# A change to a kernel

A Trainium2 kernel in Tile for eight cores. Each change is traced through the code before it is run; then its result is given, and at the end why.

## The inputs

From the reference program:

~~~python
kernel_name = 'mk_seq_postln_d1_jaxref_r4_9d5e8f'
~~~

The reference program's inputs, by name, type and shape, before any split over the cores:

~~~text
L0_attn_hidden_states: bfloat16 [1, 2048, 512]
L0_attn_Wq: bfloat16 [512, 2048]
L0_attn_bq: bfloat16 [2048]
L0_attn_Wcmp: bfloat16 [512, 1]
L0_attn_bcmp: bfloat16 [1]
L0_attn_Wk: bfloat16 [512, 128]
L0_attn_bk: bfloat16 [128]
L0_attn_Wv: bfloat16 [512, 128]
L0_attn_bv: bfloat16 [128]
L0_attn_Wlk: bfloat16 [512, 2048]
L0_attn_blk: bfloat16 [2048]
L0_attn_Wlv: bfloat16 [512, 2048]
L0_attn_blv: bfloat16 [2048]
L0_attn_qn_w: bfloat16 [128]
L0_attn_kn_w: bfloat16 [128]
L0_attn_Wo: bfloat16 [2048, 512]
L0_attn_bo: bfloat16 [512]
L0_ffn_gate_w: bfloat16 [16, 512]
L0_ffn_expert_bias: bfloat16 [16]
L0_ffn_w1: bfloat16 [16, 512, 352]
L0_ffn_w2: bfloat16 [16, 352, 512]
L0_ffn_w3: bfloat16 [16, 512, 352]
L0_ffn_sw1: bfloat16 [512, 704]
L0_ffn_sw2: bfloat16 [704, 512]
L0_ffn_sw3: bfloat16 [512, 704]
~~~

## The kernel

This version passes the check below.

~~~python
from concourse import mybir
import concourse.bass as bass
import numpy as np
import ml_dtypes
A = mybir.AluOpType
ACT = mybir.ActivationFunctionType
X = mybir.AxisListType.X
BF = mybir.dt.bfloat16
F = mybir.dt.float32
ALL = ("core_a", "core_b", "hbm")
RG = [list(range(8))]
NEG = -1e30
NT = 16
NA = 6
def input_shard_spec():
    col = (None, ALL)
    return {
        "L0_attn_Wq": col,
        "L0_attn_Wlk": col,
        "L0_attn_Wlv": col,
        "L0_attn_bq": (ALL,),
        "L0_attn_blk": (ALL,),
        "L0_attn_blv": (ALL,),
    }
def _tables():
    half = 32
    inv = 1.0 / 10000.0 ** (np.arange(half, dtype=np.float32) * np.float32(2.0 / 64))
    inv = inv.astype(np.float32)
    def cs(pos):
        ang = pos.astype(np.float32)[..., None] * inv
        c, s = np.cos(ang), np.sin(ang)
        cc = np.concatenate([c, c], -1)
        ss = np.concatenate([s, -s], -1)
        return cc, ss
    p = np.arange(128)[:, None]
    cc, ss = cs(np.arange(NT)[None, :] * 128 + p)
    ce, se = cs((np.arange(4)[None, :] * 128 + p + 1) * 4 - 1)
    return cc, ss, ce, se
def kernel(tc, ins, outs):
    nc = tc.nc
    out = outs[0][:]
    bf = ml_dtypes.bfloat16
    g = {k[3:]: v[:] for k, v in ins.items()}
    x = g["attn_hidden_states"][0]
    def inline(a, name):
        return nc.inline_tensor(np.ascontiguousarray(a), name=name)
    ccn, ssn, cen, sen = _tables()
    q_ = np.arange(128)[:, None]
    k_ = np.arange(128)[None, :]
    mprev = np.where(k_ >= q_, 0.0, NEG)
    mcur = np.where(k_ <= q_, 0.0, NEG)
    cmask = np.where(np.arange(32)[None, :] * 4 + 3 <= q_, 0.0, NEG)
    bmask = (q_ // 4 == np.arange(32)[None, :]).astype(np.float32)
    e0 = np.zeros((128, 128)); e0[0] = 1.0
    ident = np.eye(128)
    cb = np.concatenate([ident, 0.5 * ident, e0, mprev, mcur, cmask, bmask], 1).astype(bf)
    cb_d = inline(cb, "cb")
    tabd = inline(np.stack([ccn, ssn], 2).astype(np.float32), "tab")
    tabed = inline(np.stack([cen, sen], 2).astype(np.float32), "tabe")
    idf_d = inline(np.eye(128, dtype=np.float32), "idf")
    pid = nc.sync.partition_id()
    tt, ts = nc.vector.tensor_tensor, nc.vector.tensor_scalar
    def collective(o, i, **kw):
        with tc.collective(replica_groups=RG, shared_outs=[o], sems=1) as cc:
            (r,) = cc.sems
            n = cc.remote_dma_broadcast_einops(o, i, remote_sem=r, **kw)
            cc.wait_inc(r, n, acquire=[o])
    with (
        tc.sbuf_pool(name="keep", bufs=1) as K,
        tc.sbuf_pool(name="kwk", bufs=2) as KW,
        tc.tile_pool(name="dr", bufs=1, space=bass.MemoryType.DRAM) as DR,
        tc.psum_pool(name="ps", bufs=1) as PS,
    ):
        def pR(shape, dt=F):
            return PS.tile(shape, dt, tag="R", bufs=3, name="pR")
        def pS(shape, dt=F):
            return PS.tile(shape, dt, tag="S", bufs=2, name="pS")
        def pQ(shape, dt=F):
            return PS.tile(shape, dt, tag="Q", bufs=1, name="pQ")
        def pX(shape, dt=F):
            return PS.tile(shape, dt, tag="X", bufs=1, name="pX")
        def pL(shape, dt=F):
            return PS.tile(shape, dt, tag="L", bufs=1, name="pL")
        cbt = K.tile([128, cb.shape[1]], BF, name="cbt")
        ide, idh, e0t = cbt[:, 0:128], cbt[:, 128:256], cbt[:, 256:384]
        mloc, cmk, bmk = cbt[:, 384:640], cbt[:, 640:672], cbt[:, 672:704]
        idf = K.tile([128, 128], F, name="idf")
        mhalf = K.tile([128, 4], F, name="mhalf")
        wo = K.tile([128, 16, 512], BF, name="wo")
        w1a = K.tile([128, 4, 2816], BF, name="w1a")
        w3a = K.tile([128, 4, 2816], BF, name="w3a")
        w2a = K.tile([128, NA, 512], BF, name="w2a")
        s1 = K.tile([128, 4, 704], BF, name="s1")
        s3 = K.tile([128, 4, 704], BF, name="s3")
        s2 = K.tile([128, 6, 512], BF, name="s2")
        rctx = [K.tile([128, 8, 256], BF, name=f"rctx{r}") for r in range(2)]
        xres = K.tile([128, 2, 512], BF, name="xres")
        bot = K.tile([128, 512], BF, name="bot")
        gw = K.tile([16, 512], BF, name="gw")
        gwT = K.tile([128, 4, 16], F, name="gwT")
        eb = K.tile([128, 16], BF, name="eb")
        x1, x1T, cwb = [], [], []
        def post_tiles(P, r):
            x1.append(P.tile([128, 512], F, name=f"x1_{r}"))
            x1T.append(P.tile([128, 4, 128], BF, name=f"x1T{r}"))
            cwb.append(P.tile([128, 16, 128], BF, name=f"cwb{r}"))
        post_tiles(K, 0)
        cwd = [DR.tile([16, 128], BF, name=f"cwd{r}") for r in range(2)]
        w2v = g["ffn_w2"].rearrange("e h d -> (e h) d").rearrange("(k p) d -> p k d", p=128)
        def ln_stats(s):
            st6 = KW.tile([128, 6], F, tag="st6", name="st6")
            mv = KW.tile([128, 2], F, tag="mv", name="mv")
            rs = KW.tile([128, 1], F, tag="rs", name="rs")
            nc.vector.bn_stats(out=st6[:], in_=s)
            nc.vector.bn_aggr(out=mv[:], in_=st6[:])
            ts(out=rs[:], in0=mv[:, 1:2], scalar1=1e-5, scalar2=None, op0=A.add)
            nc.gpsimd.tensor_tensor(out=rs[:], in0=rs[:], in1=mhalf[:, 0:1], op=A.pow)
            return mv, rs
        def ln_apply(o, s, mv, rs):
            ts(out=o, in0=s, scalar1=mv[:, 0:1], scalar2=rs[:], op0=A.subtract, op1=A.mult)
        def post(r):
            pP = pQ
            p = (pQ if r else pX)([128, 512])
            for R_ in range(8):
                for h in range(2):
                    nc.tensor.matmul(p[:], lhsT=rctx[r][:, R_, 128 * h:128 * h + 128], rhs=wo[:, 2 * R_ + h], start=(R_ == 0 and h == 0), stop=False)
                if R_ in (2, 5):
                    yield
            nc.tensor.matmul(p[:], lhsT=e0t, rhs=bot[:], start=False, stop=True)
            if r == 0:
                yield
            sres = KW.tile([128, 512], F, tag="sres", bufs=1, name="sres")
            tt(out=sres[:], in0=p[:], in1=xres[:, r], op=A.add)
            mv, rs = ln_stats(sres[:])
            yield
            ln_apply(x1[r][:], sres[:], mv, rs)
            yield
            pt = pP([128, 4, 128])
            for k in range(4):
                nc.tensor.transpose(pt[:, k], x1[r][:, 128 * k:128 * k + 128], idf[:])
            x1Tf = KW.tile([128, 4, 128], F, tag="x1Tf", bufs=1, name="x1Tf")
            nc.scalar.copy(out=x1T[r][:], in_=pt[:])
            nc.vector.tensor_copy(out=x1Tf[:], in_=pt[:])
            yield
            pg = pP([128, 16])
            for k in range(4):
                nc.tensor.matmul(pg[:], lhsT=x1Tf[:, k], rhs=gwT[:, k], start=(k == 0), stop=(k == 3))
            sc = KW.tile([128, 16], F, tag="sc", name="sc")
            nc.scalar.activation(out=sc[:], in_=pg[:], func=ACT.Tanh, scale=0.5)
            yield
            ts(out=sc[:], in0=sc[:], scalar1=0.5, scalar2=0.5, op0=A.mult, op1=A.add)
            sb = KW.tile([128, 16], F, tag="sb", name="sb")
            tt(out=sb[:], in0=sc[:], in1=eb[:], op=A.add)
            gp = KW.tile([128, 8], F, tag="gp", name="gp")
            nc.vector.memset(gp[:], NEG)
            nc.vector.reduce_max(out=gp[:, 0:4], in_=sb[:].rearrange("p (a b) -> p a b", b=4), axis=X)
            t8 = KW.tile([128, 8], F, tag="t8", name="t8")
            nc.vector.max(out=t8[:], in_=gp[:])
            gm = KW.tile([128, 4], F, tag="gm", name="gm")
            ts(out=gm[:], in0=gp[:, 0:4], scalar1=t8[:, 1:2], scalar2=None, op0=A.is_ge)
            ts(out=gm[:], in0=gm[:], scalar1=1e30, scalar2=NEG, op0=A.mult, op1=A.add)
            sb4 = sb[:].rearrange("p (a b) -> p a b", b=4)
            tt(out=sb4, in0=sb4, in1=gm[:].unsqueeze(2).to_broadcast([128, 4, 4]), op=A.add)
            t82 = KW.tile([128, 8], F, tag="t82", name="t82")
            nc.vector.max(out=t82[:], in_=sb[:])
            den = KW.tile([128, 1], F, tag="den", name="den")
            cw = KW.tile([128, 16], F, tag="cw", name="cw")
            nc.vector.scalar_tensor_tensor(out=cw[:], in0=sb[:], scalar=t82[:, 3:4], in1=sc[:], op0=A.is_ge, op1=A.mult, accum_out=den[:])
            nc.vector.reciprocal(out=den[:], in_=den[:])
            ts(out=cw[:], in0=cw[:], scalar1=den[:], scalar2=None, op0=A.mult)
            yield
            pcw = pP([16, 128])
            nc.tensor.transpose(pcw[:], cw[:], idf[:])
            cwT = KW.tile([16, 128], BF, tag="cwT", name="cwT")
            nc.vector.tensor_copy(out=cwT[:], in_=pcw[:])
            nc.sync.dma_start(out=cwd[r][:], in_=cwT[:])
            nc.sync.dma_start(out=cwb[r][:], in_=cwd[r][:].partition_broadcast(128))
        tiles = [("s", j, 64 if j == 5 else 128) for j in range(6)] + [("e", j, 128) for j in range(44)]
        shared_b = [tiles[0:4], tiles[4:6]]
        expert_b = [tiles[6 + 4 * i:10 + 4 * i] for i in range(11)]
        late = {}
        def cw_regions(j0, n):
            res = []
            for j in range(j0, j0 + n):
                a = 128 * j
                while a < 128 * j + 128:
                    e = a // 352
                    b = min(352 * (e + 1), 128 * j + 128)
                    if a == 128 * j and b == a + 128 and res and res[-1][2] == e and res[-1][1] == (0, 128) and res[-1][0][1] == j - j0:
                        res[-1][0][1] += 1
                    else:
                        lo_, hi_ = a - 128 * j, b - 128 * j
                        for c0_, c1_ in ([(32, 64), (64, 128)] if lo_ == 32 else [(lo_, hi_)]):
                            res.append(([j - j0, j - j0 + 1], (c0_, c1_), e))
                    a = b
            return res
        w2x = []
        def w2t(j):
            if j < NA:
                return w2a[:, j]
            if j < NA + 20:
                return w2x[(j - NA) // 4][:, (j - NA) % 4]
            return late["w2b"][:, j - NA - 20]
        def load_w2x(tag):
            a = NA + 4 * len(w2x)
            w2x.append(K.tile([128, 4, 512], BF, tag=tag, bufs=3 if tag == "xT" else 2, name="w2x"))
            nc.sync.dma_start(out=w2x[-1][:], in_=w2v[:, a:a + 4])
        def ffn(r, batches):
            py = pL([128, 512])
            pend = None
            def second(bt, hh, first, last):
                for i, (kd, j, m) in enumerate(bt):
                    w = s2[0:m, j] if kd == "s" else w2t(j)
                    nc.tensor.matmul(py[:], lhsT=hh[0:m, i], rhs=w, start=(first and i == 0), stop=(last and i == len(bt) - 1))
            for bi, bt in enumerate(batches):
                n = len(bt)
                pa, pb = pS([128, 4, 128]), pR([128, 4, 128])
                for i, (kd, j, m) in enumerate(bt):
                    wa, wb, off = (s1, s3, 0) if kd == "s" else (w1a, w3a, 0) if j < 22 else (late["w1b"], late["w3b"], 22)
                    c0 = 128 * (j - off)
                    for w, pp in ((wa, pa), (wb, pb)):
                        for k in range(4):
                            nc.tensor.matmul(pp[0:m, i], lhsT=w[:, k, c0:c0 + m], rhs=x1T[r][:, k], start=(k == 0), stop=(k == 3))
                sa = KW.tile([128, 4, 128], BF, tag="sa", name="sa")
                hh = KW.tile([128, 4, 128], BF, tag="hh", bufs=3, name="hh")
                regs = [(slice(0, 128), slice(0, n))] if bt[-1][2] == 128 else [(slice(0, 128), slice(0, n - 1)), (slice(0, 64), slice(n - 1, n))]
                for a, b in regs:
                    nc.scalar.activation(out=sa[a, b], in_=pa[a, b], func=ACT.Silu)
                    tt(out=hh[a, b], in0=pb[a, b], in1=sa[a, b], op=A.mult)
                if bt[0][0] == "e":
                    for (ta, tb), (pa_, pb_), e in cw_regions(bt[0][1], n):
                        v = hh[pa_:pb_, ta:tb]
                        tt(out=v, in0=v, in1=cwb[r][pa_:pb_, e].unsqueeze(1).to_broadcast([pb_ - pa_, tb - ta, 128]), op=A.mult)
                if pend is not None:
                    second(*pend, first=(bi == 1), last=False)
                pend = (bt, hh)
                yield
            second(*pend, first=False, last=True)
            s = KW.tile([128, 512], F, tag="sres", bufs=1, name="sres")
            tt(out=s[:], in0=py[:], in1=x1[r][:], op=A.add)
            mv, rs = ln_stats(s[:])
            for i in range(2):
                ln_apply(late["yo"][r][:, i], s[:, 256 * i:256 * i + 256], mv, rs)
        with (
            tc.sbuf_pool(name="att", bufs=1) as T,
            tc.sbuf_pool(name="wk", bufs=2) as W,
        ):
            wqkv = T.tile([128, 4, 768], BF, name="wqkv")
            wkv = T.tile([128, 4, 256], BF, name="wkv")
            wc = T.tile([128, 4, 1], BF, name="wc")
            brow = T.tile([128, 768 + 256], BF, name="brow")
            wn = T.tile([128, 2, 128], BF, name="wn")
            wn2 = T.tile([128, 2, 128], F, name="wn2")
            ckT = T.tile([128, 512], BF, name="ckT")
            cv = T.tile([128, 4, 128], BF, name="cv")
            ctxT = [T.tile([128, 8, 256], BF, name=f"ctxT{r}") for r in range(2)]
            psp_bufs = [T.tile([128, 2, 512], BF, name=f"psp{i}") for i in range(2)]
            xv = x.rearrange("(t p) d -> p t d", p=128)
            xn, tabs, ft = [None] * 4, [None] * 4, [None] * NT
            def load_chunk(c):
                s4 = slice(4 * c, 4 * c + 4)
                xn[c] = K.tile([128, 4, 512], BF, tag="xn", bufs=2, name="xn")
                nc.sync.dma_start(out=xn[c][:], in_=xv[:, s4])
            def load_tab(c):
                tabs[c] = W.tile([128, 4, 2, 64], F, tag="tab", bufs=2, name="tab")
                nc.sync.dma_start(out=tabs[c][:], in_=tabd[:][:, 4 * c:4 * c + 4])
            nc.vector.memset(mhalf[:], -0.5)
            nc.gpsimd.memset(brow[:], 0.0)
            nc.scalar.dma_start(out=cbt[:], in_=cb_d[:])
            load_chunk(0)
            for i, w, q in ((0, "Wq", nc.sync), (1, "Wlk", nc.scalar), (2, "Wlv", nc.sync)):
                q.dma_start(out=wqkv[:, :, 256 * i:256 * i + 256], in_=g["attn_" + w].rearrange("(k p) d -> p k d", p=128))
            nc.scalar.dma_start(out=wc[:], in_=g["attn_Wcmp"].rearrange("(k p) o -> p k o", p=128))
            nc.scalar.dma_start(out=idf[:], in_=idf_d[:])
            nc.scalar.dma_start(out=wn[:, 0], in_=g["attn_qn_w"].partition_broadcast(128))
            nc.scalar.dma_start(out=wn[:, 1], in_=g["attn_kn_w"].partition_broadcast(128))
            for i, n in enumerate(("bq", "blk", "blv")):
                nc.sync.dma_start(out=brow[0:1, 256 * i:256 * i + 256], in_=g["attn_" + n].unsqueeze(0))
            load_tab(0)
            for i, n in enumerate(("k", "v")):
                nc.sync.dma_start(out=wkv[:, :, 128 * i:128 * i + 128], in_=g["attn_W" + n].rearrange("(k p) d -> p k d", p=128))
            for i, n in enumerate(("k", "v")):
                nc.sync.dma_start(out=brow[0:1, 768 + 128 * i:768 + 128 * i + 128], in_=g["attn_b" + n].unsqueeze(0))
            tabe = T.tile([128, 4, 2, 64], F, name="tabe")
            nc.sync.dma_start(out=tabe[:], in_=tabed[:])
            load_chunk(1)
            load_tab(1)
            nc.gpsimd.memset(bot[:], 0.0)
            nc.gpsimd.tensor_copy(out=wn2[:, 0], in_=wn[:, 0])
            nc.gpsimd.tensor_scalar(out=wn2[:, 1], in0=wn[:, 1], scalar1=128 ** 0.5, scalar2=None, op0=A.mult)
            def fold(t):
                c, tl = t // 4, t % 4
                ft[t] = W.tile([128, 2, 2, 64], F, tag="ft", bufs=3, name="ft")
                nc.gpsimd.tensor_tensor(out=ft[t][:], in0=tabs[c][:, tl].unsqueeze(1).to_broadcast([128, 2, 2, 64]), in1=wn2[:, :, 0:64].unsqueeze(2).to_broadcast([128, 2, 2, 64]), op=A.mult)
            xT = [None] * 4
            def load_late(i):
                if i == 0:
                    nc.sync.dma_start(out=bot[0:1, :], in_=g["attn_bo"].unsqueeze(0))
                    nc.sync.dma_start(out=eb[:], in_=g["ffn_expert_bias"].partition_broadcast(128))
                    nc.sync.dma_start(out=gw[:], in_=g["ffn_gate_w"])
                    nc.sync.dma_start(out=wo[:], in_=g["attn_Wo"].rearrange("(k p) d -> p k d", p=128))
                    nc.sync.dma_start(out=xres[:, 0], in_=x[bass.ds(pid * 128, 128), :])
                    nc.sync.dma_start(out=xres[:, 1], in_=x[bass.ds(pid * 128 + 1024, 128), :])
                elif i == 1:
                    nc.sync.dma_start(out=s1[:], in_=g["ffn_sw1"].rearrange("(k p) h -> p k h", p=128))
                    nc.sync.dma_start(out=s3[:], in_=g["ffn_sw3"].rearrange("(k p) h -> p k h", p=128))
                    nc.sync.dma_start(out=s2[:, 0:5], in_=g["ffn_sw2"][0:640].rearrange("(k p) d -> p k d", p=128))
                    nc.sync.dma_start(out=s2[0:64, 5], in_=g["ffn_sw2"][640:704])
                    for e in range(8):
                        for d, s in ((w1a, "ffn_w1"), (w3a, "ffn_w3")):
                            nc.sync.dma_start(out=d[:, :, 352 * e:352 * e + 352], in_=g[s][e].rearrange("(k p) h -> p k h", p=128))
                    nc.sync.dma_start(out=w2a[:], in_=w2v[:, 0:NA])
            def chunk(c):
                xT[c] = K.tile([128, 4, 512], BF, tag="xT", bufs=3, name="xT")
                for t in range(4):
                    p = (pR if c < 2 else pX)([128, 4, 128], BF)
                    for k in range(4):
                        nc.tensor.transpose(p[:, k], xn[c][:, t, 128 * k:128 * k + 128], ide)
                    o = xT[c][:, :, 128 * t:128 * t + 128]
                    if c == 0 or t % 2 == 0:
                        nc.vector.tensor_copy(out=o, in_=p[:])
                    else:
                        nc.scalar.copy(out=o, in_=p[:])
                    yield
            def compress(c):
                pl = pX([128, 4])
                for t in range(4):
                    for k in range(4):
                        nc.tensor.matmul(pl[:, t:t + 1], lhsT=xT[c][:, k, 128 * t:128 * t + 128], rhs=wc[:, k, :], start=(k == 0), stop=(k == 3))
                L = W.tile([128, 4], F, tag="L", name="L")
                nc.vector.tensor_copy(out=L[:], in_=pl[:])
                yield
                plt = pX([4, 128])
                nc.tensor.transpose(plt[:], L[:], idf[:])
                LT = W.tile([4, 32, 4], F, tag="LT", name="LT")
                mg = W.tile([4, 32], F, tag="mg", name="mg")
                v = plt[:].rearrange("p (a b) -> p a b", b=4)
                nc.vector.reduce_max(out=mg[:], in_=v, axis=X)
                tt(out=LT[:], in0=v, in1=mg[:].unsqueeze(2).to_broadcast([4, 32, 4]), op=A.subtract)
                nc.scalar.activation(out=LT[:], in_=LT[:], func=ACT.Exp)
                yield
                nc.vector.reduce_sum(out=mg[:], in_=LT[:], axis=X)
                nc.vector.reciprocal(out=mg[:], in_=mg[:])
                tt(out=LT[:], in0=LT[:], in1=mg[:].unsqueeze(2).to_broadcast([4, 32, 4]), op=A.mult)
                yield
                pw = pX([128, 4])
                nc.tensor.transpose(pw[:], LT[:].rearrange("p a b -> p (a b)"), idf[0:4, 0:4])
                wt = W.tile([128, 4], F, tag="wt", name="wt")
                nc.vector.tensor_copy(out=wt[:], in_=pw[:])
                Ws = W.tile([128, 4, 32], BF, tag="Ws", name="Ws")
                tt(out=Ws[:], in0=bmk.unsqueeze(1).to_broadcast([128, 4, 32]), in1=wt[:].unsqueeze(2).to_broadcast([128, 4, 32]), op=A.mult)
                yield
                ET = W.tile([128, 4, 128], BF, tag="ET", name="ET")
                pe = pX([128, 4, 128])
                for k in range(4):
                    for t in range(4):
                        nc.tensor.matmul(pe[:, k, 32 * t:32 * t + 32], lhsT=xn[c][:, t, 128 * k:128 * k + 128], rhs=Ws[:, t, :], start=True, stop=True)
                nc.scalar.copy(out=ET[:], in_=pe[:])
                yield
                p = pX([128, 256])
                for k in range(4):
                    nc.tensor.matmul(p[:], lhsT=ET[:, k], rhs=wkv[:, k, :], start=(k == 0), stop=False)
                nc.tensor.matmul(p[:], lhsT=e0t, rhs=brow[:, 768:1024], start=False, stop=True)
                sE = W.tile([128, 1], F, tag="sE", name="sE")
                j = W.tile([128, 128], BF, tag="junk", name="junk")
                nc.scalar.activation(out=j[:], in_=p[:, 0:128], func=ACT.Square, accum_out=sE[:])
                nc.scalar.copy(out=cv[:, c], in_=p[:, 128:256])
                AE = W.tile([128, 2, 64], F, tag="AE", name="AE")
                AEb = W.tile([128, 128], BF, tag="AEb", name="AEb")
                if c == 0:
                    tt(out=tabe[:], in0=tabe[:], in1=wn2[:, 1, 0:64].unsqueeze(1).unsqueeze(1).to_broadcast([128, 4, 2, 64]), op=A.mult)
                tt(out=AE[:], in0=p[:, 0:64].unsqueeze(1).to_broadcast([128, 2, 64]), in1=tabe[:, c], op=A.mult)
                tt(out=AEb[:, 0:32], in0=AE[:, 0, 0:32], in1=AE[:, 1, 32:64], op=A.add)
                tt(out=AEb[:, 32:64], in0=AE[:, 0, 32:64], in1=AE[:, 1, 0:32], op=A.add)
                tt(out=AEb[:, 64:128], in0=p[:, 64:128], in1=wn2[:, 1, 64:128], op=A.mult)
                nc.gpsimd.tensor_scalar(out=sE[:], in0=sE[:], scalar1=128e-6, scalar2=None, op0=A.add)
                nc.gpsimd.tensor_tensor(out=sE[:], in0=sE[:], in1=mhalf[:, 0:1], op=A.pow)
                dgE = W.tile([128, 128], BF, tag="dgE", name="dgE")
                nc.gpsimd.tensor_tensor(out=dgE[:], in0=ide, in1=sE[:].to_broadcast([128, 128]), op=A.mult)
                yield
                p2 = pX([128, 128])
                nc.tensor.matmul(p2[:], lhsT=AEb[:], rhs=dgE[:], start=True, stop=True)
                nc.scalar.copy(out=ckT[:, 128 * c:128 * c + 128], in_=p2[:])
            def gate_t():
                p = pR([128, 4, 16], BF)
                for k in range(4):
                    nc.tensor.transpose(p[:, k], gw[:, 128 * k:128 * k + 128], cbt[0:16, 0:16])
                nc.vector.tensor_copy(out=gwT[:], in_=p[:])
                yield
            qk = [None] * NT
            vv = [None] * NT
            st_ = {}
            def prepA(t):
                c, tl = t // 4, t % 4
                tk = slice(128 * tl, 128 * tl + 128)
                pq = pQ([128, 4, 128])
                for k in range(4):
                    nc.tensor.matmul(pq[:], lhsT=xT[c][:, k, tk], rhs=wqkv[:, k, 0:512], start=(k == 0), stop=False)
                nc.tensor.matmul(pq[:], lhsT=e0t, rhs=brow[:, 0:512], start=False, stop=True)
                pv = pL([128, 2, 128])
                for k in range(4):
                    nc.tensor.matmul(pv[:], lhsT=xT[c][:, k, tk], rhs=wqkv[:, k, 512:768], start=(k == 0), stop=False)
                nc.tensor.matmul(pv[:], lhsT=e0t, rhs=brow[:, 512:768], start=False, stop=True)
                vv[t] = W.tile([128, 2, 128], BF, tag="vv", bufs=7, name="vv")
                nc.scalar.copy(out=vv[t][:], in_=pv[:])
                st_["A", t] = (pq, pv)
            def square(t):
                pq, pv = st_["A", t]
                ss = W.tile([128, 4], F, tag="ss", bufs=2, name="ss")
                for i in range(4):
                    j = W.tile([128, 128], BF, tag="junk", name="junk")
                    nc.scalar.activation(out=j[:], in_=pq[:, i], func=ACT.Square, accum_out=ss[:, i:i + 1])
                st_["Q", t] = ss
            def rinv(t):
                ss = st_.pop(("Q", t))
                rr = W.tile([128, 4], F, tag="rr", name="rr")
                nc.gpsimd.tensor_scalar(out=rr[:], in0=ss[:], scalar1=128e-6, scalar2=None, op0=A.add)
                nc.gpsimd.tensor_tensor(out=rr[:], in0=rr[:], in1=mhalf[:], op=A.pow)
                st_["I", t] = rr
            def dgm(t):
                rr = st_.pop(("I", t))
                dg = W.tile([128, 4, 128], BF, tag="dg", bufs=3, name="dg")
                (nc.vector if t < 2 else nc.gpsimd).tensor_tensor(out=dg[:], in0=ide.unsqueeze(1).to_broadcast([128, 4, 128]), in1=rr[:].unsqueeze(2).to_broadcast([128, 4, 128]), op=A.mult)
                st_["D", t] = dg
            def rope(t):
                pq, _ = st_.pop(("A", t))
                Aq = W.tile([128, 4, 2, 64], F, tag="Aq", name="Aq")
                Ab = W.tile([128, 4, 128], BF, tag="Ab", bufs=3, name="Ab")
                P4 = pq[:].rearrange("p (a b) d -> p a b d", a=2)
                Ab4 = Ab[:].rearrange("p (a b) d -> p a b d", a=2)
                for a in range(2):
                    tt(out=Aq[:, 2 * a:2 * a + 2], in0=P4[:, a, :, 0:64].unsqueeze(2).to_broadcast([128, 2, 2, 64]), in1=ft[t][:, a].unsqueeze(1).to_broadcast([128, 2, 2, 64]), op=A.mult)
                tt(out=Ab4[:, :, :, 64:128], in0=P4[:, :, :, 64:128], in1=wn2[:, :, 64:128].unsqueeze(2).to_broadcast([128, 2, 2, 64]), op=A.mult)
                eng = nc.vector if t < 2 else nc.gpsimd
                eng.tensor_tensor(out=Ab[:, :, 0:32], in0=Aq[:, :, 0, 0:32], in1=Aq[:, :, 1, 32:64], op=A.add)
                eng.tensor_tensor(out=Ab[:, :, 32:64], in0=Aq[:, :, 0, 32:64], in1=Aq[:, :, 1, 0:32], op=A.add)
                st_["B", t] = Ab
            def prepB(t):
                Ab, dg = st_.pop(("B", t)), st_.pop(("D", t))
                pt = pR([128, 4, 128])
                for i in range(4):
                    nc.tensor.matmul(pt[:, i], lhsT=Ab[:, i], rhs=dg[:, i], start=True, stop=True)
                qk[t] = W.tile([128, 4, 128], BF, tag="qk", bufs=4, name="qk")
                nc.scalar.copy(out=qk[t][:], in_=pt[:])
            def score(t):
                Wd = 32 * (t + 1)
                lo = 0 if t > 0 else 1
                st = W.tile([128, 4], F, tag="st", bufs=3, name="st")
                psl = pL([128, 2, 256])
                for h in range(2):
                    nc.tensor.matmul(psl[:, h, 128 * lo:256], lhsT=ide, rhs=mloc[:, 128 * lo:256], start=True, stop=False)
                    if t > 0:
                        nc.tensor.matmul(psl[:, h, 0:128], lhsT=qk[t][:, h], rhs=qk[t - 1][:, 2 + h], start=False, stop=False)
                    nc.tensor.matmul(psl[:, h, 128:256], lhsT=qk[t][:, h], rhs=qk[t][:, 2 + h], start=False, stop=True)
                nml = W.tile([128, 2], F, tag="nml", name="nml")
                nc.vector.reduce_max(out=nml[:], in_=psl[:, :, 128 * lo:256], axis=X, negate=True)
                if Wd <= 256:
                    ps_ = pS([128, 2, 256])
                    pss = [ps_[:, h, 0:Wd] for h in range(2)]
                else:
                    pss = [pS([128, 512])[:, 0:Wd] for h in range(2)]
                for h in range(2):
                    nc.tensor.matmul(pss[h], lhsT=qk[t][:, h], rhs=ckT[:, 0:Wd], start=True, stop=False)
                    nc.tensor.matmul(pss[h][:, Wd - 32:Wd], lhsT=ide, rhs=cmk, start=False, stop=True)
                Pl = W.tile([128, 2, 256], BF, tag="Pl", name="Pl")
                for h in range(2):
                    nc.scalar.activation(out=Pl[:, h, 128 * lo:256], in_=psl[:, h, 128 * lo:256], func=ACT.Exp, bias=nml[:, h:h + 1], accum_out=st[:, h:h + 1])
                tv = W.tile([128, 2, 8], F, tag="tv", name="tv")
                nms = W.tile([128, 2], F, tag="nms", name="nms")
                for h in range(2):
                    nc.vector.max(out=tv[:, h], in_=pss[h])
                ts(out=nms[:], in0=tv[:, :, 0], scalar1=-1e29, scalar2=-1.0, op0=A.max, op1=A.mult)
                es = W.tile([128, 2, 512], BF, tag="es", bufs=1, name="es")
                st_["S", t] = (st, pss, tv, nms, es, Pl)
            def exps(t):
                st, pss, tv, nms, es, Pl = st_["S", t]
                Wd = 32 * (t + 1)
                for h in range(2):
                    nc.scalar.activation(out=es[:, h, 0:Wd], in_=pss[h], func=ACT.Exp, bias=nms[:, h:h + 1])
            def select(t):
                st, pss, tv, nms, es, Pl = st_.pop(("S", t))
                Wd = 32 * (t + 1)
                Ps = psp_bufs[t % 2]
                for h in range(2):
                    nc.vector.scalar_tensor_tensor(out=Ps[:, h, 0:Wd], in0=pss[h], scalar=tv[:, h, 7:8], in1=es[:, h, 0:Wd], op0=A.is_ge, op1=A.mult, accum_out=st[:, 2 + h:3 + h])
                ts(out=st[:], in0=st[:], scalar1=1e-9, scalar2=None, op0=A.max)
                rc = W.tile([128, 4], F, tag="rc", name="rc")
                nc.vector.reciprocal(out=rc[:], in_=st[:])
                dg = W.tile([128, 4, 128], BF, tag="dga", name="dga")
                nc.gpsimd.tensor_tensor(out=dg[:], in0=idh.unsqueeze(1).to_broadcast([128, 4, 128]), in1=rc[:].unsqueeze(2).to_broadcast([128, 4, 128]), op=A.mult)
                st_["P", t] = (Pl, Ps, dg)
            def trans(t):
                Pl, Ps, dg = st_.pop(("P", t))
                nb = (32 * (t + 1) + 127) // 128
                lo = 0 if t > 0 else 1
                ptl = pR([128, 2, 2, 128])
                for h in range(2):
                    for b in range(lo, 2):
                        nc.tensor.matmul(ptl[:, h, b], lhsT=Pl[:, h, 128 * b:128 * b + 128], rhs=dg[:, h], start=True, stop=True)
                if nb <= 2:
                    p_ = pR([128, 2, 2, 128])
                    pts = [p_[:, 0], p_[:, 1]]
                else:
                    p_ = None
                    pts = [pR([128, 4, 128]) for h in range(2)]
                for h in range(2):
                    for b in range(nb):
                        nc.tensor.matmul(pts[h][:, b], lhsT=Ps[:, h, 128 * b:128 * b + 128], rhs=dg[:, 2 + h], start=True, stop=True)
                st_["C", t] = (ptl, p_, pts)
            def tcopy(t, part):
                nb = (32 * (t + 1) + 127) // 128
                lo = 0 if t > 0 else 1
                if part == 0:
                    ptl, p_, pts = st_["C", t]
                    PTl = W.tile([128, 2, 2, 128], BF, tag="PTl", bufs=1, name="PTl")
                    PTs = W.tile([128, 2, 4, 128], BF, tag="PTs", bufs=1, name="PTs")
                    nc.scalar.copy(out=PTl[:, :, lo:2], in_=ptl[:, :, lo:2])
                    if nb > 2:
                        nc.scalar.copy(out=PTs[:, 1, 0:nb], in_=pts[1][:, 0:nb])
                    st_["T", t] = (PTl, PTs)
                else:
                    ptl, p_, pts = st_.pop(("C", t))
                    PTl, PTs = st_["T", t]
                    if nb <= 2:
                        nc.vector.tensor_copy(out=PTs[:, :, 0:nb], in_=p_[:, :, 0:nb])
                    else:
                        nc.vector.tensor_copy(out=PTs[:, 0, 0:nb], in_=pts[0][:, 0:nb])
            def pv_(t):
                PTl, PTs = st_.pop(("T", t))
                nb = (32 * (t + 1) + 127) // 128
                lo = 0 if t > 0 else 1
                pc = pR([128, 2, 128])
                for h in range(2):
                    ops = [(vv[t - 1 + b][:, h], PTl[:, h, b]) for b in range(lo, 2)]
                    ops += [(cv[:, b], PTs[:, h, b]) for b in range(nb)]
                    for i, (l, r) in enumerate(ops):
                        nc.tensor.matmul(pc[:, h], lhsT=l, rhs=r, start=(i == 0), stop=(i == len(ops) - 1))
                nc.scalar.copy(out=ctxT[t // 8][:, t % 8], in_=pc[:].rearrange("p a b -> p (a b)"))
            po0 = post(0)
            f0 = ffn(0, shared_b + expert_b)
            calls = {(8, "B"): [gate_t()]}
            def at(gen, *keys):
                for k in keys:
                    calls.setdefault(k, []).append(gen)
            ch = [chunk(c) for c in range(4)]
            com = [compress(c) for c in range(4)]
            at(com[1], (-1, "A"), (-1, "C"), (0, "A"), (0, "C"), (1, "A"), (2, "A"))
            at(ch[2], (0, "B"), (0, "C"), (1, "B"), (1, "C"))
            at(com[2], (2, "A"), (3, "A"), (3, "C"), (4, "A"), (4, "C"), (5, "A"), (6, "A"))
            at(ch[3], (2, "B"), (2, "C"), (3, "B"), (3, "C"))
            at(com[3], (4, "A"), (5, "A"), (5, "C"), (6, "A"), (6, "C"), (7, "A"), (8, "A"))
            at(po0, (10, "B"), (11, "B"), (12, "A"), (12, "C"), (13, "A"), (13, "C"), (14, "A"), (15, "S"), (15, "C"))
            at(f0, (15, "A"), (16, "S"), (16, "C"))
            def run(s, k):
                for g_ in calls.get((s, k), ()):
                    next(g_, None)
            def ok(t):
                return 0 <= t < NT
            with tc.manual_schedule(engines={mybir.EngineType.PE, mybir.EngineType.Activation, mybir.EngineType.DVE, mybir.EngineType.Pool}):
                for _ in ch[0]:
                    pass
                for _ in range(3):
                    next(com[0])
                fold(0)
                prepA(0)
                next(com[0])
                square(0)
                next(com[0])
                rinv(0)
                rope(0)
                dgm(0)
                next(com[0])
                for _ in ch[1]:
                    pass
                fold(1)
                prepA(1)
                prepB(0)
                square(1)
                next(com[0], None)
                load_chunk(2)
                rinv(1)
                rope(1)
                dgm(1)
                fold(2)
                prepA(2)
                square(2)
                next(com[1])
                for b in psp_bufs:
                    nc.gpsimd.memset(b[:], 0.0)
                for s in range(-1, NT + 1):
                    if s in (0, 4):
                        load_tab(s // 4 + 2)
                    if s == 1:
                        load_chunk(3)
                    if s in (1, 3):
                        load_late(s // 2)
                    if s in (5, 7):
                        load_w2x("xn")
                    if s in (6, 9, 12):
                        load_w2x("xT")
                    if s == 9:
                        collective(rctx[0][:], ctxT[0][:], rearrange="R P S F -> S P R F")
                    if ok(s + 3):
                        rinv(s + 3)
                        rope(s + 3)
                        dgm(s + 3)
                    if ok(s - 1):
                        tcopy(s - 1, 0)
                        if s == 16:
                            tcopy(s - 1, 1)
                    if ok(s + 1):
                        score(s + 1)
                        exps(s + 1)
                    if ok(s - 1) and s < 16:
                        tcopy(s - 1, 1)
                    run(s, "S")
                    run(s, "A")
                    if ok(s + 2):
                        prepB(s + 2)
                    if ok(s + 4):
                        fold(s + 4)
                        prepA(s + 4)
                    run(s, "B")
                    if ok(s - 1):
                        pv_(s - 1)
                    if ok(s + 4):
                        square(s + 4)
                    if ok(s + 1):
                        select(s + 1)
                    if ok(s):
                        trans(s)
                    run(s, "C")
                collective(rctx[1][:], ctxT[1][:], rearrange="R P S F -> S P R F")
        with (
            tc.sbuf_pool(name="ffn", bufs=1) as T,
        ):
            post_tiles(T, 1)
            w2b = T.tile([128, 24 - NA, 512], BF, name="w2b")
            w1b = T.tile([128, 4, 2816], BF, name="w1b")
            w3b = T.tile([128, 4, 2816], BF, name="w3b")
            og = [wo[:, 8 * r:8 * r + 8, :].rearrange("p (h c) (b d) -> p h (c b) d", h=2, b=2) for r in range(2)]
            yo = [T.tile([128, 2, 256], BF, name=f"yo{r}") for r in range(2)]
            def lw2(a, b):
                nc.sync.dma_start(out=w2b[:, a - NA - 20:b - NA - 20], in_=w2v[:, a:b])
            for e in range(8):
                for d, s in ((w1b, "ffn_w1"), (w3b, "ffn_w3")):
                    nc.sync.dma_start(out=d[:, :, 352 * e:352 * e + 352], in_=g[s][8 + e].rearrange("(k p) h -> p k h", p=128))
                if e % 2 and 26 + 6 * (e // 2) < 44:
                    lw2(26 + 6 * (e // 2), 32 + 6 * (e // 2))
            late.update(w1b=w1b, w3b=w3b, w2b=w2b, yo=yo)
            def store(r):
                o2 = [og[r][:, i] for i in range(2)]
                with tc.collective(replica_groups=RG, shared_outs=o2, sems=2) as cc:
                    for i in range(2):
                        n = cc.remote_dma_broadcast_einops(o2[i], yo[r][:, i], remote_sem=cc.sems[i], repeat="R P F -> S P R F")
                        cc.wait_inc(cc.sems[i], n, acquire=[o2[i]])
                for i in range(2):
                    nc.sync.dma_start(out=out[0, 1024 * r:1024 * r + 1024, 256 * i:256 * i + 256].rearrange("(c p) d -> p c d", p=128), in_=o2[i])
            hook = post(1)
            for i, _ in enumerate(f0):
                if i >= 2:
                    next(hook, None)
            for _ in hook:
                pass
            store(0)
            for _ in ffn(1, expert_b + shared_b):
                pass
            store(1)
~~~

## The check

Each version is built for the chip and then run in the instruction-level simulator with its race detector on. The run must end, and the outputs must be finite and agree with the reference within bounds. A version can fail by a data race, a semaphore race, a deadlock, NaN or inf, wrong values, a read of memory that it has not written, or a refusal by the build. The simulator fills memory that was never written with NaN and refuses most reads of bytes that still belong to an earlier tile. Tile gives a tile its slot at its first write; tiles of one tag take their slots in the order in which the code first writes them, while other ready work may be reordered; a deadlock over slots is found when the kernel is built.

## Change 1, to the kernel above

~~~diff
--- before.py
+++ after.py
@@ -76,9 +76,7 @@
         def pS(shape, dt=F):
             return PS.tile(shape, dt, tag="S", bufs=2, name="pS")
         def pQ(shape, dt=F):
-            return PS.tile(shape, dt, tag="Q", bufs=1, name="pQ")
-        def pX(shape, dt=F):
-            return PS.tile(shape, dt, tag="X", bufs=1, name="pX")
+            return PS.tile(shape, dt, tag="Q", bufs=2, name="pQ")
         def pL(shape, dt=F):
             return PS.tile(shape, dt, tag="L", bufs=1, name="pL")
         cbt = K.tile([128, cb.shape[1]], BF, name="cbt")
@@ -120,7 +118,7 @@
             ts(out=o, in0=s, scalar1=mv[:, 0:1], scalar2=rs[:], op0=A.subtract, op1=A.mult)
         def post(r):
             pP = pQ
-            p = (pQ if r else pX)([128, 512])
+            p = pQ([128, 512])
             for R_ in range(8):
                 for h in range(2):
                     nc.tensor.matmul(p[:], lhsT=rctx[r][:, R_, 128 * h:128 * h + 128], rhs=wo[:, 2 * R_ + h], start=(R_ == 0 and h == 0), stop=False)
@@ -266,19 +264,21 @@
                 nc.sync.dma_start(out=tabs[c][:], in_=tabd[:][:, 4 * c:4 * c + 4])
             nc.vector.memset(mhalf[:], -0.5)
             nc.gpsimd.memset(brow[:], 0.0)
+            warm = W.tile([128, 1], F, tag="warm", name="warm")
             nc.scalar.dma_start(out=cbt[:], in_=cb_d[:])
             load_chunk(0)
             for i, w, q in ((0, "Wq", nc.sync), (1, "Wlk", nc.scalar), (2, "Wlv", nc.sync)):
                 q.dma_start(out=wqkv[:, :, 256 * i:256 * i + 256], in_=g["attn_" + w].rearrange("(k p) d -> p k d", p=128))
             nc.scalar.dma_start(out=wc[:], in_=g["attn_Wcmp"].rearrange("(k p) o -> p k o", p=128))
             nc.scalar.dma_start(out=idf[:], in_=idf_d[:])
+            for i, n in enumerate(("bq", "blk", "blv")):
+                nc.scalar.dma_start(out=brow[0:1, 256 * i:256 * i + 256], in_=g["attn_" + n].unsqueeze(0))
             nc.scalar.dma_start(out=wn[:, 0], in_=g["attn_qn_w"].partition_broadcast(128))
             nc.scalar.dma_start(out=wn[:, 1], in_=g["attn_kn_w"].partition_broadcast(128))
-            for i, n in enumerate(("bq", "blk", "blv")):
-                nc.sync.dma_start(out=brow[0:1, 256 * i:256 * i + 256], in_=g["attn_" + n].unsqueeze(0))
-            load_tab(0)
+            nc.scalar.activation(out=warm[:], in_=mhalf[:, 0:1], func=ACT.Exp)
             for i, n in enumerate(("k", "v")):
                 nc.sync.dma_start(out=wkv[:, :, 128 * i:128 * i + 128], in_=g["attn_W" + n].rearrange("(k p) d -> p k d", p=128))
+            load_tab(0)
             for i, n in enumerate(("k", "v")):
                 nc.sync.dma_start(out=brow[0:1, 768 + 128 * i:768 + 128 * i + 128], in_=g["attn_b" + n].unsqueeze(0))
             tabe = T.tile([128, 4, 2, 64], F, name="tabe")
@@ -313,7 +313,7 @@
             def chunk(c):
                 xT[c] = K.tile([128, 4, 512], BF, tag="xT", bufs=3, name="xT")
                 for t in range(4):
-                    p = (pR if c < 2 else pX)([128, 4, 128], BF)
+                    p = pR([128, 4, 128], BF)
                     for k in range(4):
                         nc.tensor.transpose(p[:, k], xn[c][:, t, 128 * k:128 * k + 128], ide)
                     o = xT[c][:, :, 128 * t:128 * t + 128]
@@ -323,14 +323,14 @@
                         nc.scalar.copy(out=o, in_=p[:])
                     yield
             def compress(c):
-                pl = pX([128, 4])
+                pl = pQ([128, 4])
                 for t in range(4):
                     for k in range(4):
                         nc.tensor.matmul(pl[:, t:t + 1], lhsT=xT[c][:, k, 128 * t:128 * t + 128], rhs=wc[:, k, :], start=(k == 0), stop=(k == 3))
                 L = W.tile([128, 4], F, tag="L", name="L")
                 nc.vector.tensor_copy(out=L[:], in_=pl[:])
                 yield
-                plt = pX([4, 128])
+                plt = pQ([4, 128])
                 nc.tensor.transpose(plt[:], L[:], idf[:])
                 LT = W.tile([4, 32, 4], F, tag="LT", name="LT")
                 mg = W.tile([4, 32], F, tag="mg", name="mg")
@@ -343,7 +343,7 @@
                 nc.vector.reciprocal(out=mg[:], in_=mg[:])
                 tt(out=LT[:], in0=LT[:], in1=mg[:].unsqueeze(2).to_broadcast([4, 32, 4]), op=A.mult)
                 yield
-                pw = pX([128, 4])
+                pw = pQ([128, 4])
                 nc.tensor.transpose(pw[:], LT[:].rearrange("p a b -> p (a b)"), idf[0:4, 0:4])
                 wt = W.tile([128, 4], F, tag="wt", name="wt")
                 nc.vector.tensor_copy(out=wt[:], in_=pw[:])
@@ -351,13 +351,13 @@
                 tt(out=Ws[:], in0=bmk.unsqueeze(1).to_broadcast([128, 4, 32]), in1=wt[:].unsqueeze(2).to_broadcast([128, 4, 32]), op=A.mult)
                 yield
                 ET = W.tile([128, 4, 128], BF, tag="ET", name="ET")
-                pe = pX([128, 4, 128])
+                pe = pQ([128, 4, 128])
                 for k in range(4):
                     for t in range(4):
                         nc.tensor.matmul(pe[:, k, 32 * t:32 * t + 32], lhsT=xn[c][:, t, 128 * k:128 * k + 128], rhs=Ws[:, t, :], start=True, stop=True)
                 nc.scalar.copy(out=ET[:], in_=pe[:])
                 yield
-                p = pX([128, 256])
+                p = pQ([128, 256])
                 for k in range(4):
                     nc.tensor.matmul(p[:], lhsT=ET[:, k], rhs=wkv[:, k, :], start=(k == 0), stop=False)
                 nc.tensor.matmul(p[:], lhsT=e0t, rhs=brow[:, 768:1024], start=False, stop=True)
@@ -378,7 +378,7 @@
                 dgE = W.tile([128, 128], BF, tag="dgE", name="dgE")
                 nc.gpsimd.tensor_tensor(out=dgE[:], in0=ide, in1=sE[:].to_broadcast([128, 128]), op=A.mult)
                 yield
-                p2 = pX([128, 128])
+                p2 = pQ([128, 128])
                 nc.tensor.matmul(p2[:], lhsT=AEb[:], rhs=dgE[:], start=True, stop=True)
                 nc.scalar.copy(out=ckT[:, 128 * c:128 * c + 128], in_=p2[:])
             def gate_t():
@@ -397,15 +397,20 @@
                 for k in range(4):
                     nc.tensor.matmul(pq[:], lhsT=xT[c][:, k, tk], rhs=wqkv[:, k, 0:512], start=(k == 0), stop=False)
                 nc.tensor.matmul(pq[:], lhsT=e0t, rhs=brow[:, 0:512], start=False, stop=True)
+                st_["A", t] = pq
+                if t > 0:
+                    prepV(t)
+            def prepV(t):
+                c, tl = t // 4, t % 4
+                tk = slice(128 * tl, 128 * tl + 128)
                 pv = pL([128, 2, 128])
                 for k in range(4):
                     nc.tensor.matmul(pv[:], lhsT=xT[c][:, k, tk], rhs=wqkv[:, k, 512:768], start=(k == 0), stop=False)
                 nc.tensor.matmul(pv[:], lhsT=e0t, rhs=brow[:, 512:768], start=False, stop=True)
                 vv[t] = W.tile([128, 2, 128], BF, tag="vv", bufs=7, name="vv")
                 nc.scalar.copy(out=vv[t][:], in_=pv[:])
-                st_["A", t] = (pq, pv)
             def square(t):
-                pq, pv = st_["A", t]
+                pq = st_["A", t]
                 ss = W.tile([128, 4], F, tag="ss", bufs=2, name="ss")
                 for i in range(4):
                     j = W.tile([128, 128], BF, tag="junk", name="junk")
@@ -423,7 +428,7 @@
                 (nc.vector if t < 2 else nc.gpsimd).tensor_tensor(out=dg[:], in0=ide.unsqueeze(1).to_broadcast([128, 4, 128]), in1=rr[:].unsqueeze(2).to_broadcast([128, 4, 128]), op=A.mult)
                 st_["D", t] = dg
             def rope(t):
-                pq, _ = st_.pop(("A", t))
+                pq = st_.pop(("A", t))
                 Aq = W.tile([128, 4, 2, 64], F, tag="Aq", name="Aq")
                 Ab = W.tile([128, 4, 128], BF, tag="Ab", bufs=3, name="Ab")
                 P4 = pq[:].rearrange("p (a b) d -> p a b d", a=2)
@@ -538,18 +543,19 @@
                 nc.scalar.copy(out=ctxT[t // 8][:, t % 8], in_=pc[:].rearrange("p a b -> p (a b)"))
             po0 = post(0)
             f0 = ffn(0, shared_b + expert_b)
-            calls = {(8, "B"): [gate_t()]}
+            calls = {}
             def at(gen, *keys):
                 for k in keys:
                     calls.setdefault(k, []).append(gen)
             ch = [chunk(c) for c in range(4)]
             com = [compress(c) for c in range(4)]
-            at(com[1], (-1, "A"), (-1, "C"), (0, "A"), (0, "C"), (1, "A"), (2, "A"))
+            at(com[1], (-1, "B"), (-1, "C"), (0, "B"), (0, "C"), (1, "B"), (2, "B"))
             at(ch[2], (0, "B"), (0, "C"), (1, "B"), (1, "C"))
-            at(com[2], (2, "A"), (3, "A"), (3, "C"), (4, "A"), (4, "C"), (5, "A"), (6, "A"))
-            at(ch[3], (2, "B"), (2, "C"), (3, "B"), (3, "C"))
-            at(com[3], (4, "A"), (5, "A"), (5, "C"), (6, "A"), (6, "C"), (7, "A"), (8, "A"))
-            at(po0, (10, "B"), (11, "B"), (12, "A"), (12, "C"), (13, "A"), (13, "C"), (14, "A"), (15, "S"), (15, "C"))
+            at(com[2], (2, "C"), (3, "B"), (3, "C"), (4, "B"), (4, "C"), (5, "B"), (6, "B"))
+            at(ch[3], (3, "B"), (3, "C"), (4, "B"), (4, "C"))
+            at(com[3], (5, "C"), (6, "C"), (7, "B"), (7, "C"), (8, "B"), (8, "C"), (9, "C"))
+            at(gate_t(), (9, "B"))
+            at(po0, (10, "A"), (11, "A"), (12, "A"), (12, "C"), (13, "A"), (13, "C"), (14, "A"), (15, "S"), (15, "C"))
             at(f0, (15, "A"), (16, "S"), (16, "C"))
             def run(s, k):
                 for g_ in calls.get((s, k), ()):
@@ -563,10 +569,11 @@
                     next(com[0])
                 fold(0)
                 prepA(0)
-                next(com[0])
                 square(0)
                 next(com[0])
+                prepV(0)
                 rinv(0)
+                next(com[0])
                 rope(0)
                 dgm(0)
                 next(com[0])
@@ -575,48 +582,59 @@
                 fold(1)
                 prepA(1)
                 prepB(0)
-                square(1)
                 next(com[0], None)
                 load_chunk(2)
+                square(1)
                 rinv(1)
                 rope(1)
                 dgm(1)
-                fold(2)
-                prepA(2)
-                square(2)
-                next(com[1])
                 for b in psp_bufs:
                     nc.gpsimd.memset(b[:], 0.0)
                 for s in range(-1, NT + 1):
+                    light = s >= 12
                     if s in (0, 4):
                         load_tab(s // 4 + 2)
                     if s == 1:
                         load_chunk(3)
                     if s in (1, 3):
                         load_late(s // 2)
-                    if s in (5, 7):
+                    if s in (5, 9):
                         load_w2x("xn")
                     if s in (6, 9, 12):
                         load_w2x("xT")
                     if s == 9:
                         collective(rctx[0][:], ctxT[0][:], rearrange="R P S F -> S P R F")
-                    if ok(s + 3):
+                    if ok(s + 3) and s >= 0:
                         rinv(s + 3)
+                    if ok(s - 1):
+                        tcopy(s - 1, 0)
+                        if not light or s == 16:
+                            tcopy(s - 1, 1)
+                    if s in (10, 11):
                         rope(s + 3)
                         dgm(s + 3)
-                    if ok(s - 1):
-                        tcopy(s - 1, 0)
-                        if s == 16:
-                            tcopy(s - 1, 1)
                     if ok(s + 1):
                         score(s + 1)
-                        exps(s + 1)
-                    if ok(s - 1) and s < 16:
+                        if light:
+                            exps(s + 1)
+                    if ok(s - 1) and light and s < 16:
                         tcopy(s - 1, 1)
                     run(s, "S")
-                    run(s, "A")
+                    if s == -1:
+                        exps(0)
+                        fold(2)
+                        prepA(2)
+                        square(2)
+                        next(com[1])
+                        rinv(2)
                     if ok(s + 2):
                         prepB(s + 2)
+                    run(s, "A")
+                    if ok(s + 1) and not light and s >= 0:
+                        exps(s + 1)
+                    if ok(s + 3) and s not in (10, 11):
+                        rope(s + 3)
+                        dgm(s + 3)
                     if ok(s + 4):
                         fold(s + 4)
                         prepA(s + 4)
~~~

### Trace

1. The diff, hunk by hunk.
   - PSUM tags: `pX` is dropped and `pQ` goes from `bufs=1` to `bufs=2`.
   - `post`: `p` always takes tag Q.
   - Loads: new `warm` tile and an Exp on it. The `bq/blk/blv` rows of `brow` move to the scalar queue, and `load_tab(0)` moves later.
   - `chunk`: every transpose tile takes tag R.
   - `compress`: its six PSUM tiles take tag Q.
   - `prepA` is split, `prepV` owns `pv`/`vv`, and `st_["A", t]` holds `pq` alone.
   - `calls`: new keys for com, ch[3], gate_t and po0.
   - Prologue: com[0] is re-interleaved; tile 2's preparation moves into s = -1.
   - Loop: `rope`, `dgm`, `exps`, `tcopy` and `prepB` change places; the second "xn" load goes from s = 7 to s = 9.

2. PSUM space. Before, the tags were R 3, S 2, Q 1, X 1, L 1, which is 8 banks. Now they are R 3, S 2, Q 2, L 1, again 8. The largest tile is [128,512] F, 2 KiB, one bank. The Trainium skill's PSUM page gives 8 banks of 2 KiB per partition, so the pools fit.

3. Can tag Q need a third slot? In `compress`, `pl`, `plt`, `pw`, `pe`, `p` and `p2` are each read for the last time before the next `yield`, so each is live only inside one call. `pq(t)` lives from `prepA(t)` until `rope(t)`.
   - Prologue: `pq(0)` is live while com[0] runs `pw` and `pe`, two slots. `rope(0)` precedes the `p` call. `pq(1)` is live beside `p2`, two slots.
   - s = -1: `pq(2)` with com[1]'s `pl`, then `rope(2)` before `prepA(3)`, then `plt` beside `pq(3)`.
   - s = 5: `rope(8)`, `prepA(9)`, then com[2]'s `p` at (5,B) and com[3]'s `pl` at (5,C), one at a time beside `pq(9)`.
   - s = 9: `p2` at (9,C) beside `pq(13)`.
   In all of these at most two are live, and the releasing reads precede the next first write in every engine's code order.

4. `post(0)` holds its accumulator from (10,A) until `sres` is read at (12,C). Does `prepA` then block? At s = 10, `if s in (10, 11)` runs `rope(13)` before `run(s, "A")`, so `pq(13)` is released, `p` takes one slot and `prepA(14)` the other. At s = 11, `rope(14)` comes before `prepA(15)`. At s = 12 there is no `prepA`, `rope(15)` follows (12,A), and (12,A) allocates nothing. `pt` at (13,C), `pg` at (14,A) and `pcw` at (15,C) come after all of these. No slot cycle arises; those special cases are what keep two slots sufficient.

5. Tag R with three slots. `trans(t)` leaves two tiles live for t ≤ 7 and three for t ≥ 8, since nb > 2 once 32(t+1) > 256. ch[2] at (0,C), (1,C) and ch[3] at (3,C), (4,C) find two live and use the third, copying it out in the same call. With three live from `trans(8)`, (8,C) and (9,C) run only com[3], which uses Q. `gate_t` at (9,B) comes after both `tcopy(8, ·)` and before `trans(9)`. `prepB` runs after both tcopies in light and non-light trips. At s = 15 `f0` takes `pb` after `tcopy(14,0)` and `tcopy(14,1)`. That closes.

6. Tags S and L. `pss` is released by `select(s)` one trip before the next `score`. `psl` is read inside `score` by `reduce_max` and by the Pl exponentials, so `prepV`'s `pv` follows a released bank. `py` is first written at (16,S), after the last `score` at s = 14.

7. Dictionary flow. `prepV` runs by `if t > 0` and explicitly for 0, so `vv` is complete and in order 0, 1, 2. `rinv(2)` is in the s = -1 block and `s >= 0` guards the generic call, so there is no double pop. `rope(2)`/`dgm(2)` run at s = -1 after `prepA(2)`, `fold(2)` and `rinv(2)`. Except at s = 10 and 11, `prepB(s+2)` now precedes `rope(s+3)`, but its own `rope(s+2)` ran one trip earlier; `prepB(1)` at s = -1 uses the prologue's. `exps` runs once per tile: tile 0 in the block, s = 0..11 in the late branch, s = 12..14 under `light`, each before `select`.
   `tcopy(·,1)` runs once: s ≤ 11 at once, 12 to 15 after score, 16 in the first branch.

8. Generator counts. `compress` needs seven calls. com[0]: 3+1+1+1+1. com[1]: one plus six keys. com[2] and com[3]: seven keys each. chunk needs four, and ch[3] has four. po0 has nine keys and nine parts.
   Deadlines: `ckT` block 1 is done at (2,B), `score(4)` is at s = 3; block 2 at (6,B), `score(8)` at s = 7; block 3 at (9,C), `score(12)` at s = 11. xT[3] is complete at (4,C), com[3] starts at (5,C) and `prepA(12)` is at s = 8. `gwT` is written at (9,B) and read at (14,A).

9. SBUF rotations. xn[2]'s last read is com[2]'s `pe` at (4,C), and the first "xn" w2x load is at s = 5. xn[3]'s last read is `pe` at (8,B), and the second is at s = 9, which explains that move. At s = 9 the list appends "xn" then "xT", indices 2 and 3, rows 14 and 18; `w2t` indexes by list position, so the data match. The xT loads at 6, 9, 12 follow `prepA(7)`, `prepA(11)`, `prepA(15)`. `vv` keeps tiles s-2 to s+4, which is 7 and equals its bufs. `tab`, `ft`, `qk`, `Ab`, `dg` and `ss` need no more than before.

10. New operands. `warm` is SBUF, two slots of 4 bytes before padding, and is never read; its Exp reads `mhalf`, written by the earlier vector memset. A sum of the attention phase with 32-byte padding comes to about 207,400 bytes, against about 208 KiB, so the added 64 bytes fit. The scalar-queue DMAs into `brow[0:1]` overlap the Pool memset, and both are accesses to one tile, so dependencies order them. `prepA(0)` reads later. `tabs[0]` is still loaded before `fold(0)`.

11. The collective at s = 9 reads `ctxT[0]`, last written by `pv_(7)` at s = 8. `post(0)` at (10,A) reads `rctx[0]`, behind `cc.wait_inc(..., acquire=[o])`. Each core sends in s = 9 before any read that waits, so the earlier read adds waiting, not a cycle.

12. Weighing: the riskiest new access is `post(0)`'s long hold of a Q slot beside `pq(14)` and `pq(15)`. It closes on `if s in (10, 11)` with its early `rope(s + 3)`. Tag R's full occupancy after t = 8 closes because com uses Q. No fault was found; the forecast is a pass, with residual doubt on builder ordering.

Verdict before the run: it passes the check (chance of passing: 90 in 100).

### Result

The version passed the check.

## Why change 1 passed

A near version deadlocked:

~~~text
concourse.bass_interp.DeadlockException: Deadlock detected!
Tile w2x_2044 (needed by I-2045, InstDMACopy from kernel.py::205) is waiting for a slot of tag 'xT' of pool 'keep' (bufs=3); all of that tag's slots are held by w2x_1321, w2x_1691, xT_993.
Tile pQ_1886 (needed by I-1887, InstMatmult from kernel.py::382) is waiting for a slot of tag 'Q' of pool 'ps' (bufs=2); all of that tag's slots are held by pQ_1861, pQ_1872.
If the tiles on a line above must be live at the same time, raise bufs= for their tag or give some of them another tag.
[cut]
~~~

From that version to this one:

~~~diff
--- before.py
+++ after.py
@@ -554,5 +554,5 @@
             at(com[2], (2, "C"), (3, "B"), (3, "C"), (4, "B"), (4, "C"), (5, "B"), (6, "B"))
             at(ch[3], (3, "B"), (3, "C"), (4, "B"), (4, "C"))
-            at(com[3], (5, "C"), (6, "C"), (7, "B"), (7, "C"), (8, "B"), (8, "C"), (10, "B"))
+            at(com[3], (5, "C"), (6, "C"), (7, "B"), (7, "C"), (8, "B"), (8, "C"), (9, "C"))
             at(gate_t(), (9, "B"))
             at(po0, (10, "A"), (11, "A"), (12, "A"), (12, "C"), (13, "A"), (13, "C"), (14, "A"), (15, "S"), (15, "C"))
~~~

Tag Q has two slots, and the tight spot is s = 10. `post(0)` takes its accumulator at (10, "A") and keeps it until `sres` at (12, "C"), and `prepA(14)` takes the other slot. No third Q tile fits until `rope(14)` at s = 11. One line keeps this right: com[3] ends at `(9, "C")`, so `p2` shares with pq(13) and is copied to `ckT` first. `rope(13)`, which frees pq(13), comes before `prepA(14)`; `if s in (10, 11)` only moves it ahead of `run(s, "A")`, and the general placement further down also precedes `prepA(14)`.

The near version's seventh com[3] call sat at `(10, "B")`. Its `pQ_1886` then wanted a third slot; the holders `pQ_1861` and `pQ_1872` are likely `post(0)`'s `p` and pq(14). `tc.manual_schedule` keeps each listed engine in code order, so `trans(10)` stands behind `p2` on the tensor engine. `tcopy(10, 1)` on the vector engine needs `trans(10)` and comes before `rope(14)`, the last read of pq(14). The other reader, `square(14)`, stands behind the copy of `p2` to `ckT` on the scalar engine. That closes the cycle. The `w2x_2044` line likely follows from it: `xT_993` fits xT[3], whose last reader `prepA(15)` is stuck behind.

The rule comes from the message and the code: a third live tile of a two-slot tag blocks when the releases of both tiles that hold the slots lie behind it in engine order. The Trainium skill's PSUM page supplies the eight banks, all taken by R 3, S 2, Q 2, L 1.

On a chip. No chip run of this version is shown, and a pass in the simulator leaves that open.

The trace in hindsight. The forecast was right. Step 4 decided it: it followed `post(0)`'s slot through (12, "C") and showed that `rope(13)` and `rope(14)` leave room for `prepA(14)` and `prepA(15)`. Its last clause is false, and step 12 repeats it: the special cases for s = 10 and 11 are not what keeps two slots sufficient. In the general place, after `exps` and before `prepA(s + 4)`, `rope(13)` and `rope(14)` would still free their slots in time, because (10, "A") takes only one Q tile and (11, "A") takes none. Step 3 placed `p2` at (9, "C") beside pq(13), which is exactly the placement the near version lacked, though it did not say that a call at `(10, "B")`, after `prepA(14)`, would deadlock. The pass settles step 12's remaining doubt about the builder's ordering for this version. Recounts agree: nine parts of po0, seven com[3] calls, eight banks, and an attention-phase sum of 207,488 bytes against the step's "about 207,400".

To carry over. When two PSUM tags are merged into one with two slots, list the long-held tile and every other tile of that tag at each schedule point, and check that for any third tile the releases of the two tiles holding the slots do not both sit behind it in the engines' fixed order.
